# A change to a kernel

A Trainium2 kernel in Tile for eight cores. Each change is traced through the code before it is run; then its result is given, and at the end why.

## The inputs

From the reference program:

~~~python
kernel_name = 'mk_seq_postln_d1_jaxref_r4_942cfd'
~~~

The reference program's inputs, by name, type and shape, before any split over the cores:

~~~text
L0_attn_x: bfloat16 [4, 2048, 256]
L0_attn_sin: bfloat16 [1369, 16]
L0_attn_cos: bfloat16 [1369, 16]
L0_attn_w_qkv: bfloat16 [256, 768]
L0_attn_b_qkv: bfloat16 [768]
L0_attn_w_proj: bfloat16 [256, 256]
L0_attn_b_proj: bfloat16 [256]
L0_ffn_w_gate: bfloat16 [704, 256]
L0_ffn_w_up: bfloat16 [704, 256]
L0_ffn_w_down: bfloat16 [256, 704]
~~~

## The kernel

This version passes the check below.

~~~python
import concourse.bass as bass
import concourse.tile as tile
from concourse import mybir
from concourse.masks import make_identity
F32 = mybir.dt.float32
BF16 = mybir.dt.bfloat16
I32 = mybir.dt.int32
ALU = mybir.AluOpType
ACTF = mybir.ActivationFunctionType
AX = mybir.AxisListType
N_TOK, C, H, DH = 2048, 256, 16, 16
N_ROPE = 1369
PREFIX = N_TOK - N_ROPE
OWN = N_TOK // 2
INTER = 704
GROUP = [list(range(8))]
ALL = ("core_a", "core_b", "hbm")
def input_shard_spec():
    return {
        "L0_attn_x": (("core_a", "core_b"), None, None),
        "L0_ffn_w_gate": (ALL, None),
        "L0_ffn_w_up": (ALL, None),
        "L0_ffn_w_down": (ALL, None),
    }
def kernel(tc, ins, outs):
    nc = tc.nc
    x = ins["L0_attn_x"]
    cos, sin = ins["L0_attn_cos"], ins["L0_attn_sin"]
    w_qkv, b_qkv = ins["L0_attn_w_qkv"], ins["L0_attn_b_qkv"]
    w_proj, b_proj = ins["L0_attn_w_proj"], ins["L0_attn_b_proj"]
    w_gate, w_up, w_down = ins["L0_ffn_w_gate"], ins["L0_ffn_w_up"], ins["L0_ffn_w_down"]
    out = outs[0]
    V, S, G, T, SY = nc.vector, nc.scalar, nc.gpsimd, nc.tensor, nc.sync
    from contextlib import ExitStack
    with ExitStack() as es:
        pool = lambda **k: es.enter_context(tc.tile_pool(**k))
        cst = pool(name="cst", bufs=1)
        dram = pool(name="dram", bufs=1, space=bass.MemoryType.DRAM)
        wk = pool(name="wk", bufs=2)
        pP = pool(name="pP", bufs=12)
        psS = es.enter_context(tc.psum_pool(name="psS", bufs=3))
        psO = es.enter_context(tc.psum_pool(name="psO", bufs=1))
        psM = es.enter_context(tc.psum_pool(name="psM", bufs=1))
        pid = SY.partition_id()
        half = pid % 2
        vpid = V.partition_id()
        vhalf = vpid % 2
        csn = cst.tile([128, 2, 16, DH], BF16, name="csn")
        V.memset(csn[:, 0], 1.0)
        V.memset(csn[:, 1], 0.0)
        p0, j0 = PREFIX // 16, PREFIX % 16
        for i, src in ((0, cos), (1, sin)):
            S.dma_start(
                out=csn[p0 + 1 : 128, i],
                in_=src[16 - j0 : N_ROPE, :].rearrange("(p j) d -> p j d", j=16),
            )
            S.dma_start(out=csn[p0 : p0 + 1, i, j0:16, :], in_=src[0 : 16 - j0, :].unsqueeze(0))
        xn = cst.tile([128, 16, C], BF16, name="xn")
        xv = x[0, :, :].rearrange("(p j) c -> p j c", j=16)
        wqkv = cst.tile([128, 2, 3 * C], BF16, name="wqkv")
        wv_ = w_qkv[:, :].rearrange("(c p) n -> p c n", p=128)
        for q in range(4):
            hf = half if q < 2 else (1 - half)
            SY.dma_start(
                out=xn[:, q * 4 : q * 4 + 4, :],
                in_=xv[:, bass.ds(hf * 8 + (q % 2) * 4, 4), :],
            )
            if q == 0:
                S.dma_start(out=wqkv[:, :, 0 : 2 * C], in_=wv_[:, :, 0 : 2 * C])
        bqkv = cst.tile([1, 3 * C], BF16, name="bqkv")
        S.dma_start(out=bqkv[:], in_=b_qkv[:].unsqueeze(0))
        S.dma_start(out=wqkv[:, :, 2 * C : 3 * C], in_=wv_[:, :, 2 * C : 3 * C])
        bv_bc = cst.tile([128, C], BF16, name="bv_bc")
        SY.dma_start(out=bv_bc[:], in_=b_qkv[2 * C : 3 * C].partition_broadcast(128))
        bp_bc = cst.tile([128, C], BF16, name="bp_bc")
        SY.dma_start(out=bp_bc[:], in_=b_proj[:].partition_broadcast(128))
        wp = cst.tile([128, 2, C], BF16, name="wp")
        SY.dma_start(out=wp[:], in_=w_proj[:, :].rearrange("(c p) n -> p c n", p=128))
        wgu = cst.tile([88, 2, C], BF16, name="wgu")
        SY.dma_start(out=wgu[:, 0, :], in_=w_gate[:, :])
        SY.dma_start(out=wgu[:, 1, :], in_=w_up[:, :])
        wd = cst.tile([32, INTER], BF16, name="wd")
        SY.dma_start(out=wd[:], in_=w_down[:, :])
        es.enter_context(tc.manual_schedule(engines={
            mybir.EngineType.PE, mybir.EngineType.Activation, mybir.EngineType.DVE, mybir.EngineType.Pool}))
        ident = cst.tile([128, 128], BF16, name="ident")
        make_identity(nc, ident[:])
        identf = cst.tile([128, 128], F32, name="identf")
        one1 = cst.tile([1, 1], BF16, name="one1")
        G.memset(one1[:], 1.0)
        warm = cst.tile([1, 1], F32, name="warm")
        S.activation(warm[:], one1[:], ACTF.Exp)
        mhalf = cst.tile([128, 8], F32, name="mhalf")
        xT = [cst.tile([128, 2, 512], BF16, name=f"xT{i}") for i in range(4)]
        Tt = [cst.tile([128, 512], BF16, name=f"Tt{i}") for i in range(4)]
        KT = [[cst.tile([128, 512], BF16, name=f"KT{h}_{i}") for i in range(4)] for h in range(4)]
        QT = [[cst.tile([128, 512], BF16, name=f"QT{h}_{i}") for i in range(2)] for h in range(4)]
        vA = [cst.tile([128, 4, H, 32], BF16, name=f"vA{i}") for i in range(4)]
        tn = [cst.tile([128, 4, 4, 2, DH], BF16, name=f"tn{i}") for i in range(4)]
        bx = cst.tile([128, 8, C], F32, name="bx")
        bias_row = cst.tile([1, 2, H, 32], BF16, name="bias_row")
        wQK = [cst.tile([128, 2, H, 32], BF16, name=f"wqk{i}") for i in range(2)]
        bqk = cst.tile([128, 8], F32, name="bqk")
        def spread(eng, dst, src):
            eng.tensor_copy(dst[..., 0:16], src)
            eng.tensor_scalar(out=dst[..., 16:24], in0=src[..., 8:16], scalar1=-1.0, scalar2=0.0, op0=ALU.mult, op1=ALU.add)
            eng.tensor_copy(dst[..., 24:32], src[..., 0:8])
        for i in range(2):
            b_ = bqkv[:, i * C : (i + 1) * C].rearrange("p (h d) -> p h d", d=DH)
            d_ = bias_row[:, i]
            G.tensor_copy(d_[:, :, 0:16], b_)
            G.tensor_scalar(out=d_[:, :, 16:24], in0=b_[:, :, 8:16], scalar1=-1.0, scalar2=0.0, op0=ALU.mult, op1=ALU.add)
            G.tensor_copy(d_[:, :, 24:32], b_[:, :, 0:8])
        G.tensor_copy(identf[:], ident[:])
        G.memset(mhalf[:], -0.5)
        for k in range(4):
            G.memset(vA[k][:, :, :, 16:32], 0.0)
            G.memset(vA[k][:, :, :, 16:17], 1.0)
        def w_prep(i):
            for c in range(2):
                src = wqkv[:, c, i * C : (i + 1) * C].rearrange("p (h d) -> p h d", d=DH)
                d_ = wQK[i][:, c]
                V.tensor_copy(d_[:, :, 0:16], src)
                V.tensor_scalar(out=d_[:, :, 16:24], in0=src[:, :, 8:16], scalar1=-1.0, scalar2=None, op0=ALU.mult)
                V.tensor_copy(d_[:, :, 24:32], src[:, :, 0:8])
        dup = cst.tile([128, 4, 2, DH], BF16, name="dup")
        idv = ident[:].rearrange("p (g e d) -> p g e d", g=4, e=2)
        for e in range(2):
            V.tensor_tensor(out=dup[:, :, e, :], in0=idv[:, :, 0, :], in1=idv[:, :, 1, :], op=ALU.add)
        def psum(slot, shape, dt, name):
            if slot == "S":
                return psS.tile(shape, dt, name=name, tag="S")
            return psM.tile(shape, dt, name=name, tag="M")
        def tn_build(pc):
            hf = vhalf if pc < 2 else (1 - vhalf)
            for i in range(2):
                V.tensor_copy(
                    tn[pc][:, :, :, i, :],
                    csn[:, i, bass.ds(hf * 8 + (pc % 2) * 4, 4), :].unsqueeze(2).to_broadcast([128, 4, 4, DH]),
                )
        def do_T(pc, eng, slot="S"):
            ps = psum(slot, [128, 4, 128], BF16, "tps")
            for j in range(4):
                T.transpose(ps[:, j, :], tn[pc][:, j].rearrange("p g i d -> p (g i d)"), ident[:])
            f = S.copy if eng == "S" else V.tensor_copy
            f(Tt[pc][:], ps[:].rearrange("p j t -> p (j t)"))
        def do_xT(pc, eng, slot="S"):
            ps = psum(slot, [128, 2, 4, 128], BF16, "xps")
            for j in range(4):
                for c in range(2):
                    T.transpose(ps[:, c, j, :], xn[:, pc * 4 + j, c * 128 : c * 128 + 128], ident[:])
            f = S.copy if eng == "S" else V.tensor_copy
            f(xT[pc][:], ps[:].rearrange("p c j t -> p c (j t)"))
        def qk_mm(i, hg, pc, slot):
            ps = psum(slot, [128, 512], F32, "qkps")
            for c in range(2):
                T.matmul(
                    ps[:], lhsT=wQK[i][:, c, hg * 4 : hg * 4 + 4, :].rearrange("p h e -> p (h e)"),
                    rhs=xT[pc][:, c, :], start=(c == 0), stop=(c == 1),
                )
            return ps
        def do_K(hg, pc, slot="M"):
            ps = qk_mm(1, hg, pc, slot)
            V.scalar_tensor_tensor(
                out=KT[hg][pc][:], in0=ps[:], scalar=bqk[:, 4 + hg : 5 + hg], in1=Tt[pc][:], op0=ALU.add, op1=ALU.mult
            )
        def gen_Q(hg, pc, slot="M", eng="V"):
            ps = qk_mm(0, hg, pc, slot)
            qq = wk.tile([128, 512], BF16, name="qq", tag="qq")
            V.scalar_tensor_tensor(
                out=qq[:], in0=ps[:], scalar=bqk[:, hg : hg + 1], in1=Tt[pc][:], op0=ALU.add, op1=ALU.mult
            )
            yield
            ps2 = psum(slot, [128, 512], F32, "qdps")
            T.matmul(ps2[:], lhsT=dup[:].rearrange("p g e d -> p (g e d)"), rhs=qq[:], start=True, stop=True)
            (S.copy if eng == "S" else V.tensor_copy)(QT[hg][pc][:], ps2[:])
            yield
        def do_V4(pc, slot="S"):
            ps = psum(slot, [128, 4, C], F32, "vps")
            for j in range(4):
                for c in range(2):
                    T.matmul(
                        ps[:, j], lhsT=xT[pc][:, c, j * 128 : j * 128 + 128],
                        rhs=wqkv[:, c, 2 * C : 3 * C], start=(c == 0), stop=(c == 1),
                    )
            V.tensor_tensor(
                out=vA[pc][:, :, :, 0:16], in0=ps[:].rearrange("p j (h d) -> p j h d", d=DH),
                in1=bv_bc[:].rearrange("p (h d) -> p h d", d=DH).unsqueeze(1).to_broadcast([128, 4, H, DH]), op=ALU.add,
            )
        def gen_quant(src, dst, P, nb, tg, half_scale=False):
            am = wk.tile([P, nb], F32, name="am" + tg, tag="am" + tg)
            sc = wk.tile([P, nb], F32, name="sc" + tg, tag="sc" + tg)
            rc = wk.tile([P, nb], F32, name="rc" + tg, tag="rc" + tg)
            v = wk.tile([P, nb, 16], F32, name="v" + tg, tag="v" + tg)
            m = wk.tile([P, nb, 16], F32, name="m" + tg, tag="m" + tg)
            bc = lambda t: t[:].unsqueeze(2).to_broadcast([P, nb, 16])
            V.tensor_reduce(out=am[:], in_=src, axis=AX.X, op=ALU.max, apply_absolute_value=True)
            V.tensor_scalar(out=sc[:], in0=am[:], scalar1=(1.0 / 6.0) * (1 + 4e-7), scalar2=1e-12, op0=ALU.mult, op1=ALU.max)
            V.reciprocal(rc[:], sc[:])
            yield
            V.tensor_tensor(out=v[:], in0=src, in1=bc(rc), op=ALU.mult)
            V.tensor_scalar(out=m[:].bitcast(I32), in0=v[:].bitcast(I32), scalar1=0x7F800000, scalar2=None, op0=ALU.bitwise_and)
            yield
            V.tensor_scalar(out=m[:], in0=m[:], scalar1=1.0, scalar2=1.5 * 2.0**22, op0=ALU.max, op1=ALU.mult)
            V.tensor_tensor(out=v[:], in0=v[:], in1=m[:], op=ALU.add)
            yield
            V.tensor_tensor(out=v[:], in0=v[:], in1=m[:], op=ALU.subtract)
            if half_scale:
                V.tensor_scalar(out=sc[:], in0=sc[:], scalar1=0.5, scalar2=None, op0=ALU.mult)
            V.tensor_tensor(out=dst, in0=v[:], in1=bc(sc), op=ALU.mult)
            yield
        blk = lambda ap: ap.rearrange("p (b e) -> p b e", e=16)
        mine = cst.tile([128, 544], BF16, name="mine")
        every = cst.tile([128, 8, 544], BF16, name="every")
        def gen_weights():
            gq = cst.tile([88, 2, C], BF16, name="gq")
            dq = cst.tile([32, 768], BF16, name="dq")
            V.memset(dq[:, INTER:768], 0.0)
            for i in range(2):
                yield from gen_quant(blk(wgu[:, i, :]), blk(gq[:, i, :]), 88, 16, "w", half_scale=(i == 1))
            yield from gen_quant(blk(wd[:]), blk(dq[:, 0:INTER]), 32, 44, "h")
            ps = psM.tile([128, 544], BF16, name="wps", tag="M")
            for i in range(2):
                for c in range(2):
                    T.transpose(ps[:, (i * 2 + c) * 88 : (i * 2 + c + 1) * 88], gq[:, i, c * 128 : c * 128 + 128], ident[0:88, 0:88])
            for c in range(6):
                T.transpose(ps[:, 352 + c * 32 : 384 + c * 32], dq[:, c * 128 : c * 128 + 128], ident[0:32, 0:32])
            V.tensor_copy(mine[:], ps[:])
            with tc.collective(replica_groups=GROUP, shared_outs=[every[:]], sems=1) as cc:
                (recv,) = cc.sems
                cc.remote_dma_broadcast_einops(every[:], mine[:], remote_sem=recv, repeat="R p f -> S p R f")
                cc.wait_inc(recv, 16, acquire=[every[:]])
            yield
        CH = [(0, 256), (256, 256), (512, 256), (768, 128), (896, 128)]
        steps = []
        for ci, (q0, Q) in enumerate(CH):
            KS = 512 // Q
            for hg in range(4):
                for ktg in range(16 // KS):
                    for pr in range(2):
                        steps.append((ci, q0, Q, hg, ktg * KS, KS, pr))
        NP = len(steps) // 2
        sts, Ps, ops, onat = {}, {}, {}, {}
        def emit_S(i):
            if i >= len(steps):
                return
            ci, q0, Q, hg, kt0, KS, pr = steps[i]
            s = psS.tile([128, 2, 512], F32, name="sT", tag="S")
            qc = q0 % 512
            for k in range(KS):
                for gi in range(2):
                    r = 32 * (2 * pr + gi)
                    kt = kt0 + k
                    T.matmul(
                        s[:, gi, k * Q : (k + 1) * Q],
                        lhsT=KT[hg][kt // 4][r : r + 32, (kt % 4) * 128 : (kt % 4) * 128 + 128],
                        rhs=QT[hg][q0 // 512][r : r + 32, qc : qc + Q], start=True, stop=True,
                    )
            sts[i] = s
        def emit_E(i):
            p = pP.tile([128, 2, 512], BF16, name="pT", tag="P")
            S.activation(p[:], sts.pop(i)[:], ACTF.Exp, scale=0.25)
            Ps[i] = p
        def emit_PV(g):
            ci, q0, Q, hg, kt0, KS, _ = steps[2 * g]
            if kt0 == 0:
                ops[ci, hg] = psO.tile([128, Q], F32, name="oT", tag="O")
            o = ops[ci, hg]
            for k in range(KS):
                for pr in range(2):
                    p = Ps[2 * g + pr]
                    for gi in range(2):
                        h4 = 2 * pr + gi
                        kt = kt0 + k
                        T.matmul(
                            o[32 * h4 : 32 * h4 + 32, :], lhsT=vA[kt // 4][:, kt % 4, hg * 4 + h4, :],
                            rhs=p[:, gi, k * Q : (k + 1) * Q], start=(kt == 0), stop=(kt == 15),
                        )
            del Ps[2 * g], Ps[2 * g + 1]
            return kt0 + KS == 16
        def gen_finish_hg(ci, hg, slot="M"):
            q0, Q = CH[ci]
            nt = Q // 128
            o = ops.pop((ci, hg))
            if hg == 0:
                onat[ci] = wk.tile([128, nt, C], BF16, name="onat", tag="onat")
            osb = wk.tile([128, Q], F32, name="osb", tag="osb")
            V.tensor_copy(osb[:], o[:])
            yield
            ps = psum(slot, [128, nt, 4, 32], F32, "onps")
            for t in range(nt):
                T.transpose(ps[:, t].rearrange("p g e -> p (g e)"), osb[:, t * 128 : t * 128 + 128], identf[:])
            rc = wk.tile([128, nt, 4], F32, name="rcl", tag="rcl")
            V.reciprocal(rc[:], ps[:, :, :, 16])
            V.tensor_tensor(
                out=onat[ci][:, :, hg * 64 : hg * 64 + 64].rearrange("p t (g d) -> p t g d", d=DH),
                in0=ps[:, :, :, 0:16], in1=rc[:].unsqueeze(3).to_broadcast([128, nt, 4, DH]), op=ALU.mult,
            )
            yield
        obs = {}
        def gen_ln(src, dst, nt, tg):
            st6 = wk.tile([128, nt, 6], F32, name="st6" + tg, tag="st6" + tg)
            mv = wk.tile([128, nt, 2], F32, name="mv" + tg, tag="mv" + tg)
            rs = wk.tile([128, nt], F32, name="rs" + tg, tag="rs" + tg)
            for t in range(nt):
                V.bn_stats(st6[:, t], src[:, t])
                V.bn_aggr(mv[:, t], st6[:, t])
            V.tensor_scalar(out=rs[:], in0=mv[:, :, 1], scalar1=1e-5, scalar2=None, op0=ALU.add)
            G.tensor_tensor(out=rs[:], in0=rs[:], in1=mhalf[:, 0:nt], op=ALU.pow)
            yield
            for t in range(nt):
                V.tensor_scalar(
                    out=dst[:, t], in0=src[:, t], scalar1=mv[:, t, 0:1], scalar2=rs[:, t : t + 1], op0=ALU.subtract, op1=ALU.mult
                )
        def gen_ffn(ci, slot="M"):
            q0, Q = CH[ci]
            nt, j = Q // 128, q0 // 128
            on = onat.pop(ci)
            ps = psum(slot, [128, nt, 2, 128], BF16, "otps")
            for t in range(nt):
                for c in range(2):
                    T.transpose(ps[:, t, c, :], on[:, t, c * 128 : c * 128 + 128], ident[:])
            oTb = wk.tile([128, nt, 2, 128], BF16, name="oTb", tag="oTb")
            V.tensor_copy(oTb[:], ps[:])
            yield
            yp = psum(slot, [128, nt, C], F32, "yp")
            for t in range(nt):
                for c in range(2):
                    T.matmul(yp[:, t], lhsT=oTb[:, t, c, :], rhs=wp[:, c, :], start=(c == 0), stop=(c == 1))
            y = wk.tile([128, nt, C], F32, name="y", tag="y")
            V.tensor_tensor(out=y[:], in0=yp[:], in1=bx[:, j : j + nt, :], op=ALU.add)
            x1 = wk.tile([128, nt, C], F32, name="x1", tag="x1")
            yield from gen_ln(y, x1, nt, "a")
            yield
            xq = wk.tile([128, nt, C], BF16, name="xq", tag="xq")
            f_ = lambda a: a[:].rearrange("p t (b e) -> p (t b) e", e=16)
            yield from gen_quant(f_(x1), f_(xq), 128, nt * 16, "x")
            ps = psum(slot, [128, nt, 2, 128], BF16, "xqps")
            for t in range(nt):
                for c in range(2):
                    T.transpose(ps[:, t, c, :], xq[:, t, c * 128 : c * 128 + 128], ident[:])
            xqT = wk.tile([128, nt, 2, 128], BF16, name="xqT", tag="xqT")
            V.tensor_copy(xqT[:], ps[:])
            yield
            obs[ci] = wk.tile([128, nt, C], BF16, name="ob", tag="ob")
            hs = [wk.tile([128, INTER], F32, name="h", tag="h") for _ in range(nt)]
            prev = None
            for t in range(nt):
                h = hs[t]
                for s in range(4):
                    gu = psum(slot, [128, 2, 2, 88], F32, "gu")
                    for i in range(2):
                        for c in range(2):
                            o = (i * 2 + c) * 88
                            T.matmul(
                                gu[:, i], lhsT=xqT[:, t, c, :], rhs=every[:, 2 * s : 2 * s + 2, o : o + 88],
                                start=(c == 0), stop=(c == 1),
                            )
                    th = wk.tile([128, 2, 88], F32, name="th", tag="th")
                    if prev is not None:
                        next(prev, None)
                    yield lambda: S.activation(th[:], gu[:, 0], ACTF.Tanh, scale=0.5)
                    V.scalar_tensor_tensor(out=th[:], in0=th[:], scalar=1.0, in1=gu[:, 0], op0=ALU.add, op1=ALU.mult)
                    V.tensor_tensor(
                        out=h[:, s * 176 : s * 176 + 176].rearrange("p (r n) -> p r n", r=2), in0=th[:], in1=gu[:, 1], op=ALU.mult
                    )
                    yield
                if prev is not None:
                    for _ in prev:
                        yield
                prev = gen_down(ci, t, h, x1, slot)
            for _ in prev:
                yield
            every_o = cst.tile([128, 8, nt, C], BF16, name="every_o", tag="every_o")
            with tc.collective(replica_groups=GROUP, shared_outs=[every_o[:]], sems=1) as cc:
                (recv,) = cc.sems
                cc.remote_dma_broadcast_einops(
                    every_o[:].rearrange("p r t c -> p r (t c)"), obs[ci][:].rearrange("p t c -> p (t c)"),
                    remote_sem=recv, repeat="R p f -> S p R f",
                )
                cc.wait_inc(recv, 16, acquire=[every_o[:]])
            dst = out[:, :, :].rearrange("b (p h j) c -> p b h j c", h=2, p=128)
            for r in range(8):
                SY.dma_start(out=dst[:, r // 2, r % 2, j : j + nt, :], in_=every_o[:, r])
        def gen_down(ci, t, h, x1, slot):
            hq = wk.tile([128, 768], BF16, name="hq", tag="hq")
            V.memset(hq[:, INTER:768], 0.0)
            yield from gen_quant(blk(h[:]), blk(hq[:, 0:INTER]), 128, 44, "h")
            ps = psum(slot, [128, 6, 128], BF16, "hqps")
            for c in range(6):
                T.transpose(ps[:, c, :], hq[:, c * 128 : c * 128 + 128], ident[:])
            hqT = wk.tile([128, 6, 128], BF16, name="hqT", tag="hqT")
            V.tensor_copy(hqT[:], ps[:])
            yield
            y2 = psum(slot, [128, C], F32, "y2")
            for c in range(6):
                T.matmul(
                    y2[:].rearrange("p (r n) -> p r n", r=8), lhsT=hqT[:, c, :], rhs=every[:, :, 352 + c * 32 : 384 + c * 32],
                    start=(c == 0), stop=(c == 5),
                )
            z = wk.tile([128, 1, C], F32, name="z", tag="z")
            V.tensor_tensor(out=z[:, 0], in0=y2[:], in1=x1[:, t], op=ALU.add)
            yield from gen_ln(z, obs[ci][:, t : t + 1], 1, "b")
            yield
        def run(g):
            for fn in g:
                if fn is not None:
                    fn()
        tn_build(0)
        w_prep(1)
        w_prep(0)
        do_T(0, "S")
        do_xT(0, "V")
        bps = psM.tile([128, 8], F32, name="bps", tag="M")
        for i in range(2):
            for hg in range(4):
                T.matmul(
                    bps[:, i * 4 + hg : i * 4 + hg + 1],
                    lhsT=bias_row[:, i, hg * 4 : hg * 4 + 4, :].rearrange("p h e -> p (h e)"),
                    rhs=one1[:], start=True, stop=True,
                )
        V.tensor_copy(bqk[:], bps[:])
        gq0 = gen_Q(0, 0, "S", "S")
        next(gq0)
        do_K(0, 0, "S")
        run(gq0)
        emit_S(0)
        emit_S(1)
        for pc in range(1, 4):
            tn_build(pc)
        for pc in range(1, 4):
            do_T(pc, "V", "M")
            do_xT(pc, "V", "M")
            do_K(0, pc, "M")
            if pc == 1:
                emit_S(2)
        from collections import deque
        early = deque()
        for pc in range(4):
            early.append(lambda pc=pc: do_V4(pc))
        def gen_K(hg):
            for pc in range(4):
                do_K(hg, pc)
                yield
        def gen_misc():
            for j in range(8):
                G.tensor_tensor(out=bx[:, j, :], in0=xn[:, j, :], in1=bp_bc[:], op=ALU.add)
            yield
        bg = deque()
        for hg in range(1, 4):
            bg.append(gen_K(hg))
            bg.append(gen_Q(hg, 0))
        bg.append(gen_misc())
        bg.append(gen_weights())
        for hg in range(4):
            bg.append(gen_Q(hg, 1))
        pri = deque()
        deferred = []
        pend = None
        LAG = 4
        pv_next = 0
        for g in range(NP):
            emit_E(2 * g)
            for fn in deferred:
                fn()
            deferred = []
            emit_E(2 * g + 1)
            emit_S(2 * g + 3)
            emit_S(2 * g + 4)
            lag = LAG if g < NP - 12 else max(1, LAG - (g - (NP - 12)) // 3)
            while pv_next <= g - lag:
                if emit_PV(pv_next):
                    ci, _, _, hg, _, _, _ = steps[2 * pv_next]
                    pri.append(gen_finish_hg(ci, hg))
                    if hg == 3 and ci < len(CH) - 1:
                        bg.append(("ffn", ci))
                pv_next += 1
            if pend is not None:
                next(pend)
                pend = None
            if early and g % 2 == 0:
                early.popleft()()
            if pri:
                try:
                    next(pri[0])
                except StopIteration:
                    pri.popleft()
            nq = 1 if g >= 8 else 1
            while nq > 0 and bg:
                if isinstance(bg[0], tuple):
                    if pri:
                        break
                    bg[0] = gen_ffn(bg[0][1])
                try:
                    fn = next(bg[0])
                    nq -= 1
                    if fn is not None:
                        deferred.append(fn)
                        pend = bg[0]
                except StopIteration:
                    bg.popleft()
        for fn in deferred:
            fn()
        if pend is not None:
            next(pend)
        while bg:
            if isinstance(bg[0], tuple):
                while pri:
                    run(pri.popleft())
                bg[0] = gen_ffn(bg[0][1])
            run(bg.popleft())
        while pv_next < NP:
            if emit_PV(pv_next):
                ci, _, _, hg, _, _, _ = steps[2 * pv_next]
                pri.append(gen_finish_hg(ci, hg, "S"))
            pv_next += 1
        while pri:
            run(pri.popleft())
        run(gen_ffn(len(CH) - 1, "S"))
~~~

## The check

Each version is built for the chip and then run in the instruction-level simulator with its race detector on. The run must end, and the outputs must be finite and agree with the reference within bounds. A version can fail by a data race, a semaphore race, a deadlock, NaN or inf, wrong values, a read of memory that it has not written, or a refusal by the build. The simulator fills memory that was never written with NaN and refuses most reads of bytes that still belong to an earlier tile. Tile gives a tile its slot at its first write; tiles of one tag take their slots in the order in which the code first writes them, while other ready work may be reordered; a deadlock over slots is found when the kernel is built.

## Change 1, to the kernel above

~~~diff
--- before.py
+++ after.py
@@ -37,7 +37,7 @@
         cst = pool(name="cst", bufs=1)
         dram = pool(name="dram", bufs=1, space=bass.MemoryType.DRAM)
         wk = pool(name="wk", bufs=2)
-        pP = pool(name="pP", bufs=12)
+        pP = pool(name="pP", bufs=14)
         psS = es.enter_context(tc.psum_pool(name="psS", bufs=3))
         psO = es.enter_context(tc.psum_pool(name="psO", bufs=1))
         psM = es.enter_context(tc.psum_pool(name="psM", bufs=1))
@@ -165,18 +165,28 @@
                 out=KT[hg][pc][:], in0=ps[:], scalar=bqk[:, 4 + hg : 5 + hg], in1=Tt[pc][:], op0=ALU.add, op1=ALU.mult
             )
         def gen_Q(hg, pc, slot="M", eng="V"):
+            yield ("M", 0.6)
             ps = qk_mm(0, hg, pc, slot)
             qq = wk.tile([128, 512], BF16, name="qq", tag="qq")
             V.scalar_tensor_tensor(
                 out=qq[:], in0=ps[:], scalar=bqk[:, hg : hg + 1], in1=Tt[pc][:], op0=ALU.add, op1=ALU.mult
             )
-            yield
+            yield ("M", 0.6)
             ps2 = psum(slot, [128, 512], F32, "qdps")
             T.matmul(ps2[:], lhsT=dup[:].rearrange("p g e d -> p (g e d)"), rhs=qq[:], start=True, stop=True)
             (S.copy if eng == "S" else V.tensor_copy)(QT[hg][pc][:], ps2[:])
-            yield
-        def do_V4(pc, slot="S"):
-            ps = psum(slot, [128, 4, C], F32, "vps")
+        def do_TX(pc):
+            ps = psS.tile([128, 2, 1024], BF16, name="txps", tag="S")
+            for j in range(4):
+                T.transpose(ps[:, 0, j * 128 : j * 128 + 128], tn[pc][:, j].rearrange("p g i d -> p (g i d)"), ident[:])
+            for j in range(4):
+                for c in range(2):
+                    o = (c * 4 + j) * 128
+                    T.transpose(ps[:, 1, o : o + 128], xn[:, pc * 4 + j, c * 128 : c * 128 + 128], ident[:])
+            V.tensor_copy(Tt[pc][:], ps[:, 0, 0:512])
+            V.tensor_copy(xT[pc][:], ps[:, 1].rearrange("p (c t) -> p c t", c=2))
+        def do_V4(pc):
+            ps = psS.tile([128, 4, C], F32, name="vps", tag="S")
             for j in range(4):
                 for c in range(2):
                     T.matmul(
@@ -187,7 +197,10 @@
                 out=vA[pc][:, :, :, 0:16], in0=ps[:].rearrange("p j (h d) -> p j h d", d=DH),
                 in1=bv_bc[:].rearrange("p (h d) -> p h d", d=DH).unsqueeze(1).to_broadcast([128, 4, H, DH]), op=ALU.add,
             )
+        us = lambda n: (70 + n) / 960.0
         def gen_quant(src, dst, P, nb, tg, half_scale=False):
+            n = nb * 16
+            yield ("D", us(n) + 0.4)
             am = wk.tile([P, nb], F32, name="am" + tg, tag="am" + tg)
             sc = wk.tile([P, nb], F32, name="sc" + tg, tag="sc" + tg)
             rc = wk.tile([P, nb], F32, name="rc" + tg, tag="rc" + tg)
@@ -197,40 +210,42 @@
             V.tensor_reduce(out=am[:], in_=src, axis=AX.X, op=ALU.max, apply_absolute_value=True)
             V.tensor_scalar(out=sc[:], in0=am[:], scalar1=(1.0 / 6.0) * (1 + 4e-7), scalar2=1e-12, op0=ALU.mult, op1=ALU.max)
             V.reciprocal(rc[:], sc[:])
-            yield
+            yield ("D", us(n) + us(n / 2))
             V.tensor_tensor(out=v[:], in0=src, in1=bc(rc), op=ALU.mult)
             V.tensor_scalar(out=m[:].bitcast(I32), in0=v[:].bitcast(I32), scalar1=0x7F800000, scalar2=None, op0=ALU.bitwise_and)
-            yield
+            yield ("D", us(n) + us(n / 2))
             V.tensor_scalar(out=m[:], in0=m[:], scalar1=1.0, scalar2=1.5 * 2.0**22, op0=ALU.max, op1=ALU.mult)
             V.tensor_tensor(out=v[:], in0=v[:], in1=m[:], op=ALU.add)
-            yield
+            yield ("D", 2 * us(n))
             V.tensor_tensor(out=v[:], in0=v[:], in1=m[:], op=ALU.subtract)
             if half_scale:
                 V.tensor_scalar(out=sc[:], in0=sc[:], scalar1=0.5, scalar2=None, op0=ALU.mult)
             V.tensor_tensor(out=dst, in0=v[:], in1=bc(sc), op=ALU.mult)
-            yield
         blk = lambda ap: ap.rearrange("p (b e) -> p b e", e=16)
         mine = cst.tile([128, 544], BF16, name="mine")
         every = cst.tile([128, 8, 544], BF16, name="every")
+        DB = [(0, 128), (128, 256), (256, 352), (352, 480), (480, 608), (608, 704)]
         def gen_weights():
             gq = cst.tile([88, 2, C], BF16, name="gq")
-            dq = cst.tile([32, 768], BF16, name="dq")
-            V.memset(dq[:, INTER:768], 0.0)
+            dq = cst.tile([32, INTER], BF16, name="dq")
             for i in range(2):
-                yield from gen_quant(blk(wgu[:, i, :]), blk(gq[:, i, :]), 88, 16, "w", half_scale=(i == 1))
-            yield from gen_quant(blk(wd[:]), blk(dq[:, 0:INTER]), 32, 44, "h")
+                yield from gen_quant(blk(wgu[:, i, :]), blk(gq[:, i, :]), 88, 16, "x", half_scale=(i == 1))
+            yield from gen_quant(blk(wd[:]), blk(dq[:]), 32, 44, "h")
+            yield ("M", 0.7)
             ps = psM.tile([128, 544], BF16, name="wps", tag="M")
             for i in range(2):
                 for c in range(2):
                     T.transpose(ps[:, (i * 2 + c) * 88 : (i * 2 + c + 1) * 88], gq[:, i, c * 128 : c * 128 + 128], ident[0:88, 0:88])
-            for c in range(6):
-                T.transpose(ps[:, 352 + c * 32 : 384 + c * 32], dq[:, c * 128 : c * 128 + 128], ident[0:32, 0:32])
-            V.tensor_copy(mine[:], ps[:])
+            for c, (a, b) in enumerate(DB):
+                T.transpose(ps[0 : b - a, 352 + c * 32 : 384 + c * 32], dq[:, a:b], ident[0:32, 0:32])
+            V.memset(mine[96:128, :], 0.0)
+            V.tensor_copy(mine[:, 0:352], ps[:, 0:352])
+            for c, (a, b) in enumerate(DB):
+                V.tensor_copy(mine[0 : b - a, 352 + c * 32 : 384 + c * 32], ps[0 : b - a, 352 + c * 32 : 384 + c * 32])
             with tc.collective(replica_groups=GROUP, shared_outs=[every[:]], sems=1) as cc:
                 (recv,) = cc.sems
                 cc.remote_dma_broadcast_einops(every[:], mine[:], remote_sem=recv, repeat="R p f -> S p R f")
                 cc.wait_inc(recv, 16, acquire=[every[:]])
-            yield
         CH = [(0, 256), (256, 256), (512, 256), (768, 128), (896, 128)]
         steps = []
         for ci, (q0, Q) in enumerate(CH):
@@ -240,6 +255,7 @@
                     for pr in range(2):
                         steps.append((ci, q0, Q, hg, ktg * KS, KS, pr))
         NP = len(steps) // 2
+        oT = psO.tile([128, 2, 256], F32, name="oT", tag="O")
         sts, Ps, ops, onat = {}, {}, {}, {}
         def emit_S(i):
             if i >= len(steps):
@@ -264,7 +280,7 @@
         def emit_PV(g):
             ci, q0, Q, hg, kt0, KS, _ = steps[2 * g]
             if kt0 == 0:
-                ops[ci, hg] = psO.tile([128, Q], F32, name="oT", tag="O")
+                ops[ci, hg] = oT[:, (ci * 4 + hg) % 2]
             o = ops[ci, hg]
             for k in range(KS):
                 for pr in range(2):
@@ -273,21 +289,22 @@
                         h4 = 2 * pr + gi
                         kt = kt0 + k
                         T.matmul(
-                            o[32 * h4 : 32 * h4 + 32, :], lhsT=vA[kt // 4][:, kt % 4, hg * 4 + h4, :],
+                            o[32 * h4 : 32 * h4 + 32, 0:Q], lhsT=vA[kt // 4][:, kt % 4, hg * 4 + h4, :],
                             rhs=p[:, gi, k * Q : (k + 1) * Q], start=(kt == 0), stop=(kt == 15),
                         )
             del Ps[2 * g], Ps[2 * g + 1]
             return kt0 + KS == 16
-        def gen_finish_hg(ci, hg, slot="M"):
+        def gen_finish_hg(ci, hg):
             q0, Q = CH[ci]
             nt = Q // 128
             o = ops.pop((ci, hg))
             if hg == 0:
                 onat[ci] = wk.tile([128, nt, C], BF16, name="onat", tag="onat")
+            yield ("D", us(Q))
             osb = wk.tile([128, Q], F32, name="osb", tag="osb")
-            V.tensor_copy(osb[:], o[:])
-            yield
-            ps = psum(slot, [128, nt, 4, 32], F32, "onps")
+            V.tensor_copy(osb[:], o[:, 0:Q])
+            yield ("M", 0.5)
+            ps = psM.tile([128, nt, 4, 32], F32, name="onps", tag="M")
             for t in range(nt):
                 T.transpose(ps[:, t].rearrange("p g e -> p (g e)"), osb[:, t * 128 : t * 128 + 128], identf[:])
             rc = wk.tile([128, nt, 4], F32, name="rcl", tag="rcl")
@@ -296,81 +313,21 @@
                 out=onat[ci][:, :, hg * 64 : hg * 64 + 64].rearrange("p t (g d) -> p t g d", d=DH),
                 in0=ps[:, :, :, 0:16], in1=rc[:].unsqueeze(3).to_broadcast([128, nt, 4, DH]), op=ALU.mult,
             )
-            yield
-        obs = {}
-        def gen_ln(src, dst, nt, tg):
-            st6 = wk.tile([128, nt, 6], F32, name="st6" + tg, tag="st6" + tg)
-            mv = wk.tile([128, nt, 2], F32, name="mv" + tg, tag="mv" + tg)
-            rs = wk.tile([128, nt], F32, name="rs" + tg, tag="rs" + tg)
-            for t in range(nt):
-                V.bn_stats(st6[:, t], src[:, t])
-                V.bn_aggr(mv[:, t], st6[:, t])
-            V.tensor_scalar(out=rs[:], in0=mv[:, :, 1], scalar1=1e-5, scalar2=None, op0=ALU.add)
-            G.tensor_tensor(out=rs[:], in0=rs[:], in1=mhalf[:, 0:nt], op=ALU.pow)
-            yield
-            for t in range(nt):
-                V.tensor_scalar(
-                    out=dst[:, t], in0=src[:, t], scalar1=mv[:, t, 0:1], scalar2=rs[:, t : t + 1], op0=ALU.subtract, op1=ALU.mult
-                )
-        def gen_ffn(ci, slot="M"):
+        obs, left = {}, {}
+        def gen_ln(src, dst, tg):
+            yield ("D", us(256) + 0.3)
+            st6 = wk.tile([128, 6], F32, name="st6" + tg, tag="st6" + tg)
+            mv = wk.tile([128, 2], F32, name="mv" + tg, tag="mv" + tg)
+            rs = wk.tile([128, 1], F32, name="rs" + tg, tag="rs" + tg)
+            V.bn_stats(st6[:], src)
+            V.bn_aggr(mv[:], st6[:])
+            V.tensor_scalar(out=rs[:], in0=mv[:, 1:2], scalar1=1e-5, scalar2=None, op0=ALU.add)
+            G.tensor_tensor(out=rs[:], in0=rs[:], in1=mhalf[:, 0:1], op=ALU.pow)
+            yield ("D", us(256))
+            V.tensor_scalar(out=dst, in0=src, scalar1=mv[:, 0:1], scalar2=rs[:], op0=ALU.subtract, op1=ALU.mult)
+        def send_out(ci):
             q0, Q = CH[ci]
             nt, j = Q // 128, q0 // 128
-            on = onat.pop(ci)
-            ps = psum(slot, [128, nt, 2, 128], BF16, "otps")
-            for t in range(nt):
-                for c in range(2):
-                    T.transpose(ps[:, t, c, :], on[:, t, c * 128 : c * 128 + 128], ident[:])
-            oTb = wk.tile([128, nt, 2, 128], BF16, name="oTb", tag="oTb")
-            V.tensor_copy(oTb[:], ps[:])
-            yield
-            yp = psum(slot, [128, nt, C], F32, "yp")
-            for t in range(nt):
-                for c in range(2):
-                    T.matmul(yp[:, t], lhsT=oTb[:, t, c, :], rhs=wp[:, c, :], start=(c == 0), stop=(c == 1))
-            y = wk.tile([128, nt, C], F32, name="y", tag="y")
-            V.tensor_tensor(out=y[:], in0=yp[:], in1=bx[:, j : j + nt, :], op=ALU.add)
-            x1 = wk.tile([128, nt, C], F32, name="x1", tag="x1")
-            yield from gen_ln(y, x1, nt, "a")
-            yield
-            xq = wk.tile([128, nt, C], BF16, name="xq", tag="xq")
-            f_ = lambda a: a[:].rearrange("p t (b e) -> p (t b) e", e=16)
-            yield from gen_quant(f_(x1), f_(xq), 128, nt * 16, "x")
-            ps = psum(slot, [128, nt, 2, 128], BF16, "xqps")
-            for t in range(nt):
-                for c in range(2):
-                    T.transpose(ps[:, t, c, :], xq[:, t, c * 128 : c * 128 + 128], ident[:])
-            xqT = wk.tile([128, nt, 2, 128], BF16, name="xqT", tag="xqT")
-            V.tensor_copy(xqT[:], ps[:])
-            yield
-            obs[ci] = wk.tile([128, nt, C], BF16, name="ob", tag="ob")
-            hs = [wk.tile([128, INTER], F32, name="h", tag="h") for _ in range(nt)]
-            prev = None
-            for t in range(nt):
-                h = hs[t]
-                for s in range(4):
-                    gu = psum(slot, [128, 2, 2, 88], F32, "gu")
-                    for i in range(2):
-                        for c in range(2):
-                            o = (i * 2 + c) * 88
-                            T.matmul(
-                                gu[:, i], lhsT=xqT[:, t, c, :], rhs=every[:, 2 * s : 2 * s + 2, o : o + 88],
-                                start=(c == 0), stop=(c == 1),
-                            )
-                    th = wk.tile([128, 2, 88], F32, name="th", tag="th")
-                    if prev is not None:
-                        next(prev, None)
-                    yield lambda: S.activation(th[:], gu[:, 0], ACTF.Tanh, scale=0.5)
-                    V.scalar_tensor_tensor(out=th[:], in0=th[:], scalar=1.0, in1=gu[:, 0], op0=ALU.add, op1=ALU.mult)
-                    V.tensor_tensor(
-                        out=h[:, s * 176 : s * 176 + 176].rearrange("p (r n) -> p r n", r=2), in0=th[:], in1=gu[:, 1], op=ALU.mult
-                    )
-                    yield
-                if prev is not None:
-                    for _ in prev:
-                        yield
-                prev = gen_down(ci, t, h, x1, slot)
-            for _ in prev:
-                yield
             every_o = cst.tile([128, 8, nt, C], BF16, name="every_o", tag="every_o")
             with tc.collective(replica_groups=GROUP, shared_outs=[every_o[:]], sems=1) as cc:
                 (recv,) = cc.sems
@@ -380,32 +337,92 @@
                 )
                 cc.wait_inc(recv, 16, acquire=[every_o[:]])
             dst = out[:, :, :].rearrange("b (p h j) c -> p b h j c", h=2, p=128)
+            last = ci == len(CH) - 1
             for r in range(8):
-                SY.dma_start(out=dst[:, r // 2, r % 2, j : j + nt, :], in_=every_o[:, r])
-        def gen_down(ci, t, h, x1, slot):
-            hq = wk.tile([128, 768], BF16, name="hq", tag="hq")
-            V.memset(hq[:, INTER:768], 0.0)
-            yield from gen_quant(blk(h[:]), blk(hq[:, 0:INTER]), 128, 44, "h")
-            ps = psum(slot, [128, 6, 128], BF16, "hqps")
-            for c in range(6):
-                T.transpose(ps[:, c, :], hq[:, c * 128 : c * 128 + 128], ident[:])
+                e = S if last and r % 2 else SY
+                e.dma_start(out=dst[:, r // 2, r % 2, j : j + nt, :], in_=every_o[:, r])
+        def gen_ffn(ci, t, later):
+            q0, Q = CH[ci]
+            nt, j = Q // 128, q0 // 128 + t
+            if t == 0:
+                obs[ci] = wk.tile([128, nt, C], BF16, name="ob", tag="ob")
+                left[ci] = nt
+            yield ("M", us(256))
+            on = onat[ci]
+            ps = psM.tile([128, 2, 128], BF16, name="otps", tag="M")
+            for c in range(2):
+                T.transpose(ps[:, c, :], on[:, t, c * 128 : c * 128 + 128], ident[:])
+            oTb = wk.tile([128, 2, 128], BF16, name="oTb", tag="oTb")
+            V.tensor_copy(oTb[:], ps[:])
+            yield ("M", us(256))
+            yp = psM.tile([128, C], F32, name="yp", tag="M")
+            for c in range(2):
+                T.matmul(yp[:], lhsT=oTb[:, c, :], rhs=wp[:, c, :], start=(c == 0), stop=(c == 1))
+            y = wk.tile([128, C], F32, name="y", tag="y")
+            V.tensor_tensor(out=y[:], in0=yp[:], in1=bx[:, j, :], op=ALU.add)
+            x1 = wk.tile([128, C], F32, name="x1", tag="x1")
+            yield from gen_ln(y[:], x1[:], "a")
+            xq = wk.tile([128, C], BF16, name="xq", tag="xq")
+            yield from gen_quant(blk(x1[:]), blk(xq[:]), 128, 16, "x")
+            yield ("M", us(256))
+            ps = psM.tile([128, 2, 128], BF16, name="xqps", tag="M")
+            for c in range(2):
+                T.transpose(ps[:, c, :], xq[:, c * 128 : c * 128 + 128], ident[:])
+            xqT = wk.tile([128, 2, 128], BF16, name="xqT", tag="xqT")
+            V.tensor_copy(xqT[:], ps[:])
+            h = wk.tile([128, INTER], F32, name="h", tag="h")
+            for s in range(2):
+                yield ("G", 2 * us(352))
+                gu = psS.tile([128, 2, 512], F32, name="gu", tag="S")
+                for i in range(2):
+                    for c in range(2):
+                        o = (i * 2 + c) * 88
+                        T.matmul(
+                            gu[:, i, 0:352], lhsT=xqT[:, c, :], rhs=every[:, 4 * s : 4 * s + 4, o : o + 88],
+                            start=(c == 0), stop=(c == 1),
+                        )
+                def fin(gu=gu, s=s):
+                    th = wk.tile([128, 352], F32, name="th", tag="th")
+                    S.activation(th[:], gu[:, 0, 0:352], ACTF.Tanh, scale=0.5)
+                    V.scalar_tensor_tensor(
+                        out=th[:], in0=th[:], scalar=1.0, in1=gu[:, 0, 0:352], op0=ALU.add, op1=ALU.mult
+                    )
+                    V.tensor_tensor(out=h[:, s * 352 : s * 352 + 352], in0=th[:], in1=gu[:, 1, 0:352], op=ALU.mult)
+                later(fin)
+            yield ("W", 0)
+            hq = wk.tile([128, INTER], BF16, name="hq", tag="hq")
+            yield from gen_quant(blk(h[:]), blk(hq[:]), 128, 44, "h")
+            yield ("M", us(704))
+            ps = psM.tile([128, 6, 128], BF16, name="hqps", tag="M")
+            for c, (a, b) in enumerate(DB):
+                T.transpose(ps[0 : b - a, c, :], hq[:, a:b], ident[:])
             hqT = wk.tile([128, 6, 128], BF16, name="hqT", tag="hqT")
-            V.tensor_copy(hqT[:], ps[:])
-            yield
-            y2 = psum(slot, [128, C], F32, "y2")
-            for c in range(6):
+            for c in (0, 3):
+                V.tensor_copy(hqT[:, c : c + 2, :], ps[:, c : c + 2, :])
+                V.tensor_copy(hqT[0:96, c + 2, :], ps[0:96, c + 2, :])
+            yield ("M", us(256))
+            y2 = psM.tile([128, C], F32, name="y2", tag="M")
+            for c, (a, b) in enumerate(DB):
                 T.matmul(
-                    y2[:].rearrange("p (r n) -> p r n", r=8), lhsT=hqT[:, c, :], rhs=every[:, :, 352 + c * 32 : 384 + c * 32],
-                    start=(c == 0), stop=(c == 5),
+                    y2[:].rearrange("p (r n) -> p r n", r=8), lhsT=hqT[0 : b - a, c, :],
+                    rhs=every[0 : b - a, :, 352 + c * 32 : 384 + c * 32], start=(c == 0), stop=(c == 5),
                 )
-            z = wk.tile([128, 1, C], F32, name="z", tag="z")
-            V.tensor_tensor(out=z[:, 0], in0=y2[:], in1=x1[:, t], op=ALU.add)
-            yield from gen_ln(z, obs[ci][:, t : t + 1], 1, "b")
-            yield
-        def run(g):
-            for fn in g:
-                if fn is not None:
-                    fn()
+            z = wk.tile([128, C], F32, name="z", tag="z")
+            V.tensor_tensor(out=z[:], in0=y2[:], in1=x1[:], op=ALU.add)
+            yield from gen_ln(z[:], obs[ci][:, t], "b")
+            left[ci] -= 1
+            if left[ci] == 0:
+                send_out(ci)
+        class Bg:
+            def __init__(self, make):
+                self.wait = 0
+                self.gen = make(self)
+                self.step()
+            def step(self):
+                self.next = next(self.gen, None)
+            def run(self):
+                while self.next:
+                    self.step()
         tn_build(0)
         w_prep(1)
         w_prep(0)
@@ -420,100 +437,116 @@
                     rhs=one1[:], start=True, stop=True,
                 )
         V.tensor_copy(bqk[:], bps[:])
-        gq0 = gen_Q(0, 0, "S", "S")
-        next(gq0)
+        gq0 = Bg(lambda b: gen_Q(0, 0, "S", "S"))
+        gq0.step()
         do_K(0, 0, "S")
-        run(gq0)
+        gq0.run()
         emit_S(0)
+        tn_build(1)
+        do_TX(1)
         emit_S(1)
-        for pc in range(1, 4):
-            tn_build(pc)
-        for pc in range(1, 4):
-            do_T(pc, "V", "M")
-            do_xT(pc, "V", "M")
-            do_K(0, pc, "M")
-            if pc == 1:
-                emit_S(2)
-        from collections import deque
-        early = deque()
-        for pc in range(4):
-            early.append(lambda pc=pc: do_V4(pc))
+        emit_S(2)
+        do_K(0, 1, "M")
+        early = {0: [lambda: tn_build(2), lambda: do_TX(2), lambda: do_K(0, 2)],
+                 1: [lambda: tn_build(3), lambda: do_TX(3), lambda: do_K(0, 3)],
+                 2: [lambda: do_V4(0)], 4: [lambda: do_V4(1)], 6: [lambda: do_V4(2)], 8: [lambda: do_V4(3)]}
         def gen_K(hg):
             for pc in range(4):
+                yield ("M", us(512))
                 do_K(hg, pc)
-                yield
         def gen_misc():
+            yield ("D", 0)
             for j in range(8):
                 G.tensor_tensor(out=bx[:, j, :], in0=xn[:, j, :], in1=bp_bc[:], op=ALU.add)
-            yield
+        from collections import deque
+        gperiod = 0
+        todo_T = deque()
+        def later_for(b):
+            def later(fn):
+                b.wait += 1
+                def f():
+                    fn()
+                    b.wait -= 1
+                todo_T.append((gperiod + 2, f))
+            return later
         bg = deque()
         for hg in range(1, 4):
-            bg.append(gen_K(hg))
-            bg.append(gen_Q(hg, 0))
-        bg.append(gen_misc())
-        bg.append(gen_weights())
+            bg.append(lambda b, hg=hg: gen_Q(hg, 0))
+            bg.append(lambda b, hg=hg: gen_K(hg))
+        bg.append(lambda b: gen_misc())
+        bg.append(lambda b: gen_weights())
         for hg in range(4):
-            bg.append(gen_Q(hg, 1))
-        pri = deque()
-        deferred = []
-        pend = None
+            bg.append(lambda b, hg=hg: gen_Q(hg, 1))
+        pri, act = [], []
+        def on_pv(g):
+            ci, q0, Q, hg, _, _, _ = steps[2 * g]
+            pri.append(Bg(lambda b: gen_finish_hg(ci, hg)))
+            if hg == 3:
+                for t in range(Q // 128):
+                    bg.append((lambda b, t=t: gen_ffn(ci, t, later_for(b)), pri[-1]))
         LAG = 4
         pv_next = 0
+        credit = 0.0
+        def background(g, mmax):
+            nonlocal credit
+            while len(act) < 2 and bg:
+                e = bg[0]
+                if isinstance(e, tuple):
+                    if e[1].next:
+                        break
+                    e = e[0]
+                bg.popleft()
+                act.append(Bg(e))
+            m_used = g_used = 0
+            for b in list(pri) + list(act):
+                while b.next:
+                    kind, cost = b.next
+                    if kind == "W":
+                        if b.wait:
+                            break
+                        b.step()
+                        continue
+                    if credit <= 0:
+                        break
+                    if kind == "M":
+                        if m_used >= mmax:
+                            break
+                        m_used += 1
+                    elif kind == "G":
+                        if g_used or g + 2 >= NP:
+                            break
+                        g_used += 1
+                    credit -= cost
+                    b.step()
+            pri[:] = [b for b in pri if b.next]
+            act[:] = [b for b in act if b.next]
         for g in range(NP):
+            gperiod = g
             emit_E(2 * g)
-            for fn in deferred:
-                fn()
-            deferred = []
+            while todo_T and todo_T[0][0] <= g:
+                todo_T.popleft()[1]()
             emit_E(2 * g + 1)
             emit_S(2 * g + 3)
             emit_S(2 * g + 4)
             lag = LAG if g < NP - 12 else max(1, LAG - (g - (NP - 12)) // 3)
             while pv_next <= g - lag:
                 if emit_PV(pv_next):
-                    ci, _, _, hg, _, _, _ = steps[2 * pv_next]
-                    pri.append(gen_finish_hg(ci, hg))
-                    if hg == 3 and ci < len(CH) - 1:
-                        bg.append(("ffn", ci))
+                    on_pv(pv_next)
                 pv_next += 1
-            if pend is not None:
-                next(pend)
-                pend = None
-            if early and g % 2 == 0:
-                early.popleft()()
-            if pri:
-                try:
-                    next(pri[0])
-                except StopIteration:
-                    pri.popleft()
-            nq = 1 if g >= 8 else 1
-            while nq > 0 and bg:
-                if isinstance(bg[0], tuple):
-                    if pri:
-                        break
-                    bg[0] = gen_ffn(bg[0][1])
-                try:
-                    fn = next(bg[0])
-                    nq -= 1
-                    if fn is not None:
-                        deferred.append(fn)
-                        pend = bg[0]
-                except StopIteration:
-                    bg.popleft()
-        for fn in deferred:
-            fn()
-        if pend is not None:
-            next(pend)
-        while bg:
-            if isinstance(bg[0], tuple):
-                while pri:
-                    run(pri.popleft())
-                bg[0] = gen_ffn(bg[0][1])
-            run(bg.popleft())
+            for fn in early.pop(g, []):
+                fn()
+            if g >= 1:
+                credit = min(credit + 1.45, 2.0)
+                background(g, 2 if g < 8 else 1)
         while pv_next < NP:
             if emit_PV(pv_next):
-                ci, _, _, hg, _, _, _ = steps[2 * pv_next]
-                pri.append(gen_finish_hg(ci, hg, "S"))
+                on_pv(pv_next)
             pv_next += 1
-        while pri:
-            run(pri.popleft())
-        run(gen_ffn(len(CH) - 1, "S"))
+        while todo_T:
+            todo_T.popleft()[1]()
+        while pri or act or bg:
+            credit = 100.0
+            gperiod = 0
+            background(-10, 3)
+            while todo_T:
+                todo_T.popleft()[1]()
~~~

### Trace

**Step 1. Hunks in order.**
- `pP` goes from 12 to 14 slots of 2 KiB.
- `gen_Q` yields cost tuples before each part. `do_TX` is new (tag S, two banks). `do_V4` is fixed to S.
- `gen_quant` yields before each part. `us` is a cost.
- `DB` replaces six 128-wide blocks by 128/128/96 twice. `dq` and `hq` are INTER wide. `mine` is filled in pieces.
- `oT` becomes one `[128, 2, 256]` F32 tile, halves chosen by `(ci * 4 + hg) % 2`.
- `gen_finish_hg`, `gen_ln` and `gen_ffn` are rewritten, with one FFN per 128 tokens. `gu` moves to tag S and its reader is deferred through `later`.
- `send_out` puts some last stores on the ScalarE queue.
- `Bg`, `on_pv` and `background` replace the driver. `early` becomes a dict.

**Step 2. Space.** PSUM: S is 3 slots of 4 KiB (6 banks), O is 2*256*4 = 2048 B (1 bank), and M holds at most 2 KiB (1 bank). That makes 8. `txps` is 2*1024*2 = 4096 B, `gu` 4096 B, `vps` 4096 B, `hqps` 1536 B. In SBUF, `pP` grows 4 KiB, while `y`, `x1` and the x-tag quant tiles halve and the w tags vanish. No excess.

**Step 3. The DB blocks.** Each `ps[0 : b - a, 352 + c * 32 : ...]` is the transpose of `dq[:, a:b]`, 32 rows by 128 or 96. Are rows 96..127 of `mine` unwritten for c=2 and c=5? `V.memset(mine[96:128, :], 0.0)` precedes the copies, so the broadcast sends written bytes only. In the FFN, `hqT[0:96, c + 2, :]` is written for c+2 = 2 and 5, and the matmul reads `hqT[0 : b - a, c, :]` and `every[0 : b - a, ...]`, 96 rows. The blocks cover 0..704 once on both sides, so the sum is unchanged.

**Step 4. gu.** `every[:, 4 * s : 4 * s + 4, o : o + 88]` has 4*88 = 352 columns, and the output `gu[:, i, 0:352]` lies in bank i (1408 B). s=0 covers ranks 0..3 and s=1 ranks 4..7; `h[:, s * 352 : s * 352 + 352]` fills all 704 in rank order, matching `wd`. The output is flat while the moving operand is 4 by 88; the counts agree and each is a legal pattern. Whether the builder wants equal ranks is not printed. Some doubt stays.

**Step 5. Two accumulation groups in one bank of oT.** Group n fills half n%2, and its 16 kt finish before group n+1 starts. The first matmul of n+1 clears written bits across the bank and quadrant, but the Trainium skill's PSUM page says bits are cleared, not data, so half n keeps its sums. Four heads sit in four quadrants, each with its own start. Does DVE read half n while PE writes half n+1? Tile orders same-bank accesses of two engines within a tensor, so the copy and the matmuls run in traced order. A read while another group is open is allowed by the same page.

Is the copy traced before group n+2 starts? `pri` comes first in `background`. Credit can fall to about -1.6 (a `2*us(704)` step), then becomes -0.15, then 1.3, so the copy comes at most about two periods late. A group lasts 8 periods (Q=256), 4 (Q=128), or about 3 in the shrinking-lag tail, and group n+1 lies between. After the loop only PV 127 remains (lag 1). The halves hold.

**Step 6. Producers before readers in traced order.** At g=0, `emit_S(4)` needs kt 4: `do_K(0, 1, "M")` precedes the loop. Step 8 is traced at g=2 and needs `KT[0][2]`, made at g=0. Step 12 at g=4 needs `KT[0][3]`, made at g=1. Step 16 at g=6 needs hg 1: at g=1, credit 1.45 pays both Q parts (0.6 each, two M). At g=2 and g=3 `gen_K(1)` takes two parts each, finished by g=3. hg 2 is needed at g=14: Q at g=4, K at 5 and 6. hg 3 is needed at g=22; with one M per period from g=8 it ends near 12.

`vA[0..3]` are made at g=2, 4, 6, 8; PV first needs them at g=4, 6, 8, 10. `QT[.][1]` is first needed at g=62; weights cost roughly 11 credit, so these come near g=35. FFN entries queue behind weights and `gen_misc`, so `every` and `bx` are traced before use.

**Step 7. S slots with gu.** After `emit_S(2g+4)` the live tiles are s(2g+2), s(2g+3), s(2g+4). `gu` at g waits for E(2g+2), which needs only earlier PE work. `emit_S(2g+5)` uses E(2g+3) and `emit_S(2g+6)` uses E(2g+4). A second `gu` at g+1 finds gu(g), s(2g+5), s(2g+6) live. Could it wait for gu(g), whose DVE reads at g+2 sit behind another FFN's `tensor_copy` of transposes queued after the second `gu`? That would be a cycle if the slot had to be gu(g)'s.

But ACT at g+2 runs E(2g+4), Tanh, E(2g+5), and none of these needs that copy. E(2g+5) frees s(2g+5), a free slot the allocator can give. `th` has two slots, and the earlier `fin` DVE work was traced before that background. P is safe too: p(2g+5) needs p(2g-9), whose PV was traced by g-1. With slots taken from a free pool the cycle is broken.

**Step 8. Single M slot and two active generators.** Each M tile of the generators (`qkps`, `qdps`, `onps`, `otps`, `yp`, `xqps`, `hqps`, `y2`, `wps`) is allocated, written and read inside one step, so no interleaving holds it. `len(act) < 2` limits `x1`, `h`, `hq`, `xqT` and quant tags to two live tiles, equal to `bufs=2`. `onat[ci]` is read early in FFN ci, roughly 27 credit per ci against 46 earned, so `onat[ci+2]` finds a slot.

**Step 9. Deferral.** `later` raises `b.wait`; ("W", 0) holds the quant until both `fin` calls are traced, so `h` is fully written first. `g + 2 >= NP` stops a gu whose `fin` would miss the loop. Afterwards each round flushes `todo_T`, so the final while ends.

**Step 10. Start and send.** The order s0, TX(1), s1, s2 needs four slots; `do_TX(1)` is read by two DVE copies traced before s2, so s2 gets its slot. Tt comes from 512 columns of bank 0 and xT from 1024 of bank 1, with `o = (c * 4 + j) * 128` matching `p (c t)`. `send_out` runs after `left[ci]` is 0; ScalarE stores come only for the last chunk. Collectives keep one order on all cores.

**Step 11. Weighing.** No certain fault was found. The riskiest access is the second `gu` in tag S, closed by `S.activation(p[:], sts.pop(i)[:], ACTF.Exp, scale=0.25)` of step 2g+5 freeing a slot. If something fails, a slot deadlock there comes first, then a builder refusal of the flat `gu` output. The forecast is a pass.

Verdict before the run: it passes the check (chance of passing: 73 in 100).

### Result

The version passed the check.

## Why change 1 passed

A near version deadlocked:

~~~text
concourse.bass_interp.DeadlockException: Deadlock detected!
Tile pT_1572 (needed by I-1573, InstActivation from kernel.py::278) is waiting for a slot of tag 'P' of pool 'pP' (bufs=12); all of that tag's slots are held by pT_1381, pT_1383, pT_1407, pT_1409, pT_1434, pT_1436, pT_1479, pT_1481, pT_1507, pT_1509, pT_1540, pT_1542.
Tile sT_1549 (needed by I-1550, InstMatmult from kernel.py::270) is waiting for a slot of tag 'S' of pool 'psS' (bufs=3); all of that tag's slots are held by gu_1535, sT_1516, sT_1544.
If the tiles on a line above must be live at the same time, raise bufs= for their tag or give some of them another tag.
[cut]
~~~

From that version to this one:

~~~diff
--- before.py
+++ after.py
@@ -38,5 +38,5 @@
         dram = pool(name="dram", bufs=1, space=bass.MemoryType.DRAM)
         wk = pool(name="wk", bufs=2)
-        pP = pool(name="pP", bufs=12)
+        pP = pool(name="pP", bufs=14)
         psS = es.enter_context(tc.psum_pool(name="psS", bufs=3))
         psO = es.enter_context(tc.psum_pool(name="psO", bufs=1))
@@ -472,6 +472,6 @@
         bg = deque()
         for hg in range(1, 4):
+            bg.append(lambda b, hg=hg: gen_Q(hg, 0))
             bg.append(lambda b, hg=hg: gen_K(hg))
-            bg.append(lambda b, hg=hg: gen_Q(hg, 0))
         bg.append(lambda b: gen_misc())
         bg.append(lambda b: gen_weights())
@@ -485,5 +485,5 @@
                 for t in range(Q // 128):
                     bg.append((lambda b, t=t: gen_ffn(ci, t, later_for(b)), pri[-1]))
-        LAG = 5
+        LAG = 4
         pv_next = 0
         credit = 0.0
@@ -536,7 +536,7 @@
             for fn in early.pop(g, []):
                 fn()
-            if g >= 2:
+            if g >= 1:
                 credit = min(credit + 1.45, 2.0)
-                background(g, 1)
+                background(g, 2 if g < 8 else 1)
         while pv_next < NP:
             if emit_PV(pv_next):
~~~

The tightest place is tag S while one `gu` is live. A `gu` traced in period g-2 is read by a Tanh that `todo_T.append((gperiod + 2, f))` places after `emit_E(2 * g)` in period g. In period g-1, s(2g+2) then finds `gu`, s(2g) and s(2g+1) in the three slots, so PE stops until E(2g) runs. E(2g) writes a new `pT`, so its P slot must come from a PV ahead of s(2g+2) on PE.

Here `LAG = 4` and `bufs=14`: the slot is pair g-7's, whose PV was traced in g-3. No cycle.

The near version had `LAG = 5` and 12 slots. E(2g) then needs pair g-6, whose PV is traced in g-1, behind s(2g+2). The message shows this: pT_1572 waits with six pairs held, and sT_1549 waits with gu_1535, sT_1516 and sT_1544 held. The message names tiles, not periods, but the tile numbers fit the traced order: gu_1535 in g-2, then pT_1540, pT_1542, sT_1544 and sT_1549 in g-1, and pT_1572 in g. By count either the `bufs` hunk or the `LAG` hunk alone breaks the cycle (not run); the other two hunks change neither count.

The rule is the code's in-order `manual_schedule` plus the S and P slots here freed only by their last reader.

On a chip. No chip run of this version is shown, and a pass in the simulator leaves that open.

The trace in hindsight. The forecast was right. Step 7 decided it: "p(2g+5) needs p(2g-9), whose PV was traced by g-1" recounts correctly for 14 slots and lag 4, and p(2g+4) needs p(2g-10) of the same pair. It gave this to the second `gu`; the near version already stopped at the sT after one `gu`. Step 6's "near g=35" is a rough guess; a recount of the costs puts it at g=20 to 26, well before 62. Step 4 left open whether the builder takes the flat `gu` output, and step 7 leaned on any free S slot being given; the pass settles the first for the checker, and of the second it shows only that no deadlock followed, not which slot was given.

To carry over. When a deferred reader holds one slot of a tag under a fixed issue order, check that each activation which frees another slot gets its own output slot from work issued before the blocked matmul, counting lag against `bufs`.
